# A change to a kernel

A Trainium2 kernel in raw Bass. Each change is traced through the code before it is run; then its result is given, and at the end why.

## The inputs

From the reference program:

~~~python
kernel_name = 'mk_flamingo_gated_d1_seqx_r4_21e41c'
~~~

The reference program's inputs, by name, type and shape:

~~~text
x: float32 [8, 256, 512]
ctx_2048: float32 [8, 256, 512]
g_xattn: float32 [1]
g_ffn: float32 [1]
L0_ffn_norm_w: float32 [512]
L0_ffn_gate_w: float32 [16, 512]
L0_ffn_gate_b: float32 [16]
L0_ffn_w1: float32 [16, 1024, 512]
L0_ffn_b1: float32 [16, 1024]
L0_ffn_w2: float32 [16, 512, 512]
L0_ffn_b2: float32 [16, 512]
~~~

## The kernel

This version passes the check below. Parts that the changes do not touch are left out, as marked.

~~~python
from contextlib import ExitStack
import concourse.bass as bass
from concourse import mybir
ALU = mybir.AluOpType
ACT = mybir.ActivationFunctionType
AX = mybir.AxisListType
F32 = mybir.dt.float32
F32R = mybir.dt.float32r
I32 = mybir.dt.int32
U32 = mybir.dt.uint32
P = 128
TOPK = 4
LIMIT = 7.0
ALPHA = 1.702
EPS = 1e-5
DMA = 16
PIECE = 1024
def gated_attention_moe(nc, x, ctx_k, ctx_v, gates_in, norm_w, gate_wt, gate_b, w_cat, b_cat, out):
    T, H = x.shape
    B = ctx_v.shape[0]
    S = T // B
    E = gate_b.shape[0]
    I = H
    J = S // P
    KT = H // P
    WCOLS = w_cat.shape[2]
    W1COLS = KT * 2 * I
    NP1 = W1COLS // PIECE
    NPW = WCOLS // PIECE
    BPE = T // P
    CAP = E * BPE
    MAXB = T * TOPK // P + E
    MAXG = MAXB + 4
    PAIRS = J * TOPK
    t_rows = nc.dram_tensor("t_rows", [T + P, H], F32, kind="Internal").ap()
    list_rows = nc.dram_tensor("list_rows", [P * CAP, 2], F32, kind="Internal").ap()
    with ExitStack() as ctx:
        def sb(name, shape, dt=F32, stack=ctx):
            return stack.enter_context(nc.sbuf_tensor(name, shape, dt))
        def sem(name):
            return ctx.enter_context(nc.semaphore(name))
# ... lines 42 to 59 left out
        raw = sb("raw", [P, WCOLS])
        w_hi = [sb("w_hi_even", [P, WCOLS], F32R), None]
        w_lo = [sb("w_lo_even", [P, WCOLS], F32R), None]
        bias = sb("bias", [P, 2, 3 * H])
        a = ExitStack()
        x_sb = sb("x_sb", [P, 4, J, H], F32, a)
# ... lines 66 to 71 left out
        base = sb("base", [P, J, H], F32, a)
# ... lines 73 to 109 left out
        w_hi[1] = sb("w_hi_odd", [P, WCOLS], F32R)
        w_lo[1] = sb("w_lo_odd", [P, WCOLS], F32R)
# ... lines 112 to 117 left out
        xt_hi = sb("xt_hi", [P, KT, P], F32R)
        xt_lo = sb("xt_lo", [P, KT, P], F32R)
# ... lines 120 to 127 left out
        ht_hi = sb("ht_hi", [P, KT, P], F32R)
        ht_lo = sb("ht_lo", [P, KT, P], F32R)
        y_sb = sb("y_sb", [P, H])
        y_out = sb("y_out", [P, H])
        ps = [ctx.enter_context(nc.psum_tensor(f"bank{i}", [P, 512], F32)) for i in range(7)]
        ps_s, ps_o, ps_t, ps_r = ps[0:2], ps[2:4], ps[4:6], ps[6]
        ps_a, ps_b, ps_y = ps[0], ps[1], ps[6]
        ps_x_hi, ps_x_lo = ps[2][:].bitcast(F32R), ps[3][:].bitcast(F32R)
        ps_h_hi, ps_h_lo = ps[4][:].bitcast(F32R), ps[5][:].bitcast(F32R)
# ... lines 137 to 147 left out
        x_in, k_in, v_in = sem("x_in"), sem("k_in"), sem("v_in")
# ... lines 149 to 164 left out
        pool_gate = sem("pool_gate")
        raw_in = [sem(f"raw_in{k}") for k in range(NPW)]
        bias_in = sem("bias_in")
        hi1_ready, hi2_ready = sem("hi1_ready"), sem("hi2_ready")
        lo1_ready, lo2_ready = sem("lo1_ready"), sem("lo2_ready")
        gathered = sem("gathered")
        xs_hi_ready, xs_lo_ready = sem("xs_hi_ready"), sem("xs_lo_ready")
        xt_mm, xt_hi_ready, xt_lo_ready = sem("xt_mm"), sem("xt_hi_ready"), sem("xt_lo_ready")
        a_mm, b_mm, a_read, b_read = sem("a_mm"), sem("b_mm"), sem("a_read"), sem("b_read")
        m_ready, sg_ready, hid_ready = sem("m_ready"), sem("sg_ready"), sem("hid_ready")
        hid_hi_ready, hid_lo_ready = sem("hid_hi_ready"), sem("hid_lo_ready")
        ht_mm, ht_hi_ready, ht_lo_ready = sem("ht_mm"), sem("ht_hi_ready"), sem("ht_lo_ready")
        y_mm, y_ready, yo_ready = sem("y_mm"), sem("y_ready"), sem("yo_ready")
        add_args, added = sem("add_args"), sem("added")
        x_v = x.rearrange("(b j p) h -> b p j h", j=J, p=P)
# ... lines 180 to 182 left out
        t_v = t_rows[0:T, :].rearrange("(b j p) h -> b p j h", j=J, p=P)
        def wait_past(eng, s, value):
            if not isinstance(value, int) or value > 0:
                eng.wait_ge(s, value)
        def at(view, b):
            return view[bass.ds(b, 1)].squeeze(0) if not isinstance(b, int) else view[b]
        def over_experts(eng, block, own=None):
            def inner(e, parity, start, end):
                with eng.If(start < end):
                    with eng.Fori(start, end) as before:
                        block(e, parity, before + 1, before, False)
            def expert(e, parity):
                before = eng.value_load(last_block[0:1, bass.ds(e - 1, 1)], min_val=0, max_val=MAXB)
                end = eng.value_load(last_block[0:1, bass.ds(e, 1)], min_val=0, max_val=MAXB)
                block(e, parity, before + 1, before, True)
                inner(e, parity, before + 1, end)
            end = eng.value_load(last_block[0:1, 0:1], min_val=0, max_val=MAXB)
            block(0, 0, 0, None, True)
            inner(0, 0, 0, end)
            with eng.Fori(1, E - 1, 2) as e:
                expert(e, 1)
# ... lines 204 to 208 left out
        def _(sp):
            for dst, src in ((gate_in_sb[:], gates_in.partition_broadcast(P)),
# ... lines 211 to 213 left out
                sp.dma_start(dst, src).then_inc(const_in, DMA)
            def load_raw(e, pieces):
                for k in pieces:
                    c = slice(k * PIECE, (k + 1) * PIECE)
                    sp.dma_start(raw[:, c], w_cat[bass.ds(e, 1), :, c].squeeze(0)).then_inc(raw_in[k], DMA)
            def load_bias(e, parity):
                sp.dma_start(bias[:, parity, :], b_cat[bass.ds(e, 1), :].squeeze(0).partition_broadcast(P)
                             ).then_inc(bias_in, DMA)
            def stage_a(b):
                if isinstance(b, int) and b == 0:
                    sp.dma_start(x_sb[:, 0], at(x_v, 0)).then_inc(x_in, DMA)
                    sp.dma_start(k_sb[:], at(k_v, 0)).then_inc(k_in, DMA)
                    sp.dma_start(v_sb[:], at(v_v, 0)).then_inc(v_in, DMA)
                    sp.wait_ge(x_in, DMA)
                    sp.dma_start(x_sb[:, 1], at(x_v, 1)).then_inc(x_in, DMA)
                    sp.wait_ge(pads_ready, 1)
                    sp.dma_start(list_rows.rearrange("(p c) w -> p c w", p=P), pads[:]).then_inc(pads_out, DMA)
                    sp.wait_ge(dve_const, 1)
# ... lines 232 to 234 left out
                    load_raw(0, range(NPW))
            def loads(b, x_too=True):
                if x_too:
                    sp.wait_ge(x_in, DMA * (b + 2))
                    sp.dma_start(x_sb[:, bass.ds((b + 2) % 4, 1)].squeeze(1), at(x_v, b + 2)).then_inc(x_in, DMA)
                sp.wait_ge(s_mm[KT - 1], b + 1)
                sp.dma_start(k_sb[:], at(k_v, b + 1)).then_inc(k_in, DMA)
                sp.wait_ge(o_mm[J - 1], b + 1)
                sp.dma_start(v_sb[:], at(v_v, b + 1)).then_inc(v_in, DMA)
            def stores(b):
                sp.wait_ge(base_ready, b + 1)
                sp.dma_start(at(out_v, b), base[:]).then_inc(base_out, DMA)
                sp.wait_ge(t_ready, b + 1)
                sp.dma_start(at(t_v, b), t_sb[:]).then_inc(t_out, DMA)
            stage_a(0)
            loads(0)
            with sp.Fori(0, B - 3) as b:
                stores(b)
                loads(b + 1)
            stores(B - 3)
            loads(B - 2, x_too=False)
            stores(B - 2)
            stores(B - 1)
            sp.wait_ge(list_out, DMA * PAIRS * B)
            sp.dma_start(lists[:, 0:CAP, :], list_rows.rearrange("(p c) w -> p c w", p=P)).then_inc(list_in, DMA)
            sp.wait_ge(table_ready, 1)
            load_bias(1, 1)
            sp.wait_ge(hi1_ready, 1)
            sp.wait_ge(lo1_ready, 1)
            load_raw(1, range(NP1))
            sp.wait_ge(hi2_ready, 1)
            sp.wait_ge(lo2_ready, 1)
            load_raw(1, range(NP1, NPW))
            def expert_loads(e, parity, last_prev):
                sp.wait_ge(y_ready, last_prev + 2)
                load_bias(e + 1, 1 - parity)
            def raw_loads(e):
                sp.wait_ge(hi1_ready, e + 2)
                sp.wait_ge(lo1_ready, e + 2)
                load_raw(e + 2, range(NP1))
                sp.wait_ge(hi2_ready, e + 2)
                sp.wait_ge(lo2_ready, e + 2)
                load_raw(e + 2, range(NP1, NPW))
            raw_loads(0)
            with sp.Fori(1, E - 3, 2) as e:
                for k, parity in ((0, 1), (1, 0)):
# ... lines 281 to 290 left out
        def _(pool):
# ... lines 292 to 321 left out
            def gather(g):
                if isinstance(g, int) and g == 0:
                    c = column(0)
                else:
                    c = column(g)
                    wait_past(pool, gathered, DMA * g)
                    pool.sem_inc(pool_gate, 1)
                pool.tensor_copy(gather_idx[:], lists[:, bass.ds(c, 1), 0]).then_inc(pool_own, 1)
                if not (isinstance(g, int) and g == 0):
                    wait_past(pool, xs_hi_ready, g)
                    wait_past(pool, xs_lo_ready, g)
                pool.wait_ge(pool_own, g + 1)
                pool.sem_inc(pool_gate, 1)
                pool.indirect_dma_start(
                    out=xg[:], out_offset=None, in_=t_rows,
                    in_offset=bass.IndirectOffsetOnAxis(ap=gather_idx[:], axis=0)).then_inc(gathered, DMA)
            def add_rows(g):
# ... lines 339 to 341 left out
                pool.tensor_copy(add_idx[:], lists[:, bass.ds(c, 1), 0])
                pool.tensor_copy(add_gate[:], lists[:, bass.ds(c, 1), 1]).then_inc(add_args, 1)
                pool.wait_ge(add_args, g + 1)
                pool.wait_ge(yo_ready, g + 2)
                pool.sem_inc(pool_gate, 1)
                pool.indirect_dma_start(
                    out=out, out_offset=bass.IndirectOffsetOnAxis(ap=add_idx[:], axis=0),
                    in_=y_out[:], in_offset=None, compute_op=ALU.add).then_inc(added, DMA)
            pool.tensor_copy(add_idx[:], pad_i[:]).then_inc(spare_ready, 1)
            pool.wait_ge(spare_ready, 1)
            pool.indirect_dma_start(
                out=out, out_offset=bass.IndirectOffsetOnAxis(ap=add_idx[:], axis=0),
                in_=zeros[:], in_offset=None, compute_op=ALU.add).then_inc(added, DMA)
            gather(0)
            gather(1)
            def block(e, parity, g, before, first):
                gather(g + 2)
                if before is not None:
                    add_rows(before)
            last = over_experts(pool, block)
            add_rows(last)
            pool.wait_ge(added, DMA * (last + 2))
            pool.wait_ge(gathered, DMA * (last + 3))
        @block_.scalar
        def _(act):
            act.wait_ge(const_in, 4 * DMA)
            act.activation(tanh_g[:], gate_in_sb[:], ACT.Tanh).then_inc(tanh_ready, 1)
            act.wait_ge(ident_ready, 1)
            act.activation(ident_r[:], ident[:], ACT.Copy).then_inc(ident_r_ready, 1)
            def roots(r):
                act.wait_ge(radicand_ready, r + 1)
                act.activation(root[:], radicand[:], ACT.Sqrt).then_inc(root_ready, 1)
            def sigmoids(b, ns):
                for n in ns:
                    act.wait_ge(s_mm[n], b + 1)
                    if n == 0:
                        wait_past(act, o_mm[J - 1], b)
                    act.activation(score[:, n, :], ps_s[n % 2][:], ACT.Sigmoid, scale=float(S) ** -0.5
                                   ).then_inc(s_sig[n], 1)
            def turned_out(b):
                act.wait_ge(tt_mm, b + 1)
                wait_past(act, logit_mm, b)
                for j in range(J):
                    ins = act.activation(t_t[:, j].rearrange("p k t -> p (k t)"), ps_t[j][:], ACT.Copy)
                ins.then_inc(tt_ready, 1)
            def gate_sigmoid(b):
                act.wait_ge(diff_ready, b + 1)
                act.activation(sig[:], diff[:], ACT.Sigmoid).then_inc(sig_ready, 1)
            roots(0)
            roots(1)
            sigmoids(0, range(KT))
            def round_(b):
                sigmoids(b, range(0, 2))
                roots(b + 1)
                sigmoids(b, range(2, KT))
                turned_out(b - 1)
                gate_sigmoid(b - 1)
            round_(1)
            with act.Fori(2, B) as b:
                round_(b)
            roots(B + 1)
            turned_out(B - 1)
            gate_sigmoid(B - 1)
            def split_hi(e, parity, k):
                c = slice(k * PIECE, (k + 1) * PIECE)
                act.wait_ge(raw_in[k], DMA * (e + 1))
                ins = act.activation(w_hi[parity][:, c], raw[:, c], ACT.Copy)
                if k == NP1 - 1:
                    ins.then_inc(hi1_ready, 1)
                if k == NPW - 1:
                    ins.then_inc(hi2_ready, 1)
            for k in range(NPW):
                split_hi(0, 0, k)
            act.wait_ge(table_ready, 1)
            def rows_hi(g):
                act.wait_ge(gathered, DMA * (g + 1))
                wait_past(act, xt_mm, g)
                act.activation(xs_hi[:], xg[:], ACT.Copy).then_inc(xs_hi_ready, 1)
            def rows_turned(g):
                act.wait_ge(xt_mm, g + 1)
                wait_past(act, b_mm, g)
                act.activation(xt_hi[:].rearrange("p k t -> p (k t)"), ps_x_hi, ACT.Copy).then_inc(xt_hi_ready, 1)
            act.sem_inc(ht_hi_ready, 1)
            act.sem_inc(yo_ready, 1)
            rows_hi(0)
            rows_turned(0)
            def hidden_turned(g):
                act.wait_ge(ht_mm, g + 1)
                act.activation(ht_hi[:].rearrange("p k t -> p (k t)"), ps_h_hi, ACT.Copy).then_inc(ht_hi_ready, 1)
            def scale_rows(g):
                act.wait_ge(y_ready, g + 2)
                act.wait_ge(add_args, g + 1)
                act.wait_ge(added, DMA * (g + 1))
                act.activation(y_out[:], y_sb[:], ACT.Copy, scale=add_gate[:, 0:1]).then_inc(yo_ready, 1)
            def block(e, parity, g, before, first):
                nxt = first and not (isinstance(e, int) and e == E - 1)
                rows_hi(g + 1)
                if nxt:
                    if before is not None:
                        act.wait_ge(b_mm, before + 1)
                    split_hi(e + 1, 1 - parity, 0)
                if before is not None:
                    hidden_turned(before)
                act.wait_ge(m_ready, g + 1)
                act.activation(up_s[:], up_m[:], ACT.Sigmoid, scale=ALPHA).then_inc(sg_ready, 1)
                if nxt:
                    for k in range(1, 3):
                        split_hi(e + 1, 1 - parity, k)
                rows_turned(g + 1)
                if nxt:
                    split_hi(e + 1, 1 - parity, 3)
                act.wait_ge(hid_ready, g + 1)
                act.activation(hid_hi[:], hid[:], ACT.Copy).then_inc(hid_hi_ready, 1)
                if before is not None:
                    scale_rows(before)
                if nxt:
                    if before is not None:
                        act.wait_ge(y_mm, before + 1)
                    for k in range(NP1, NPW):
                        split_hi(e + 1, 1 - parity, k)
            last = over_experts(act, block)
            hidden_turned(last)
            scale_rows(last)
        @block_.vector
        def _(dve):
            class Own:
                def __init__(self):
                    self.base, self.k = 0, 0
                def next_round(self, base):
                    self.base, self.k = base, 0
            own = Own()
            def link(ins, gate=False):
                own.k += 1
                ins.then_inc(vec, 1)
                dve.wait_ge(vec, own.base + own.k)
                if gate:
                    dve.sem_inc(dve_gate, 1)
# ... lines 479 to 501 left out
            def q_stats(b):
                dve.wait_ge(x_in, DMA * (b + 1))
                norm_stats(0, lambda j: x_of(b, j))
            def radicands():
                dve.tensor_scalar(radicand[:, 0, :], mv[:, 0, :, 1], EPS, None, ALU.add)
                link(dve.tensor_scalar(radicand[:, 1, :], mv[:, 1, :, 1], EPS, None, ALU.add))
                dve.scalar_tensor_tensor(out=radicand[:, 2, :], in0=radicand[:, 1, :], scalar=EPS,
                                         in1=mv[:, 1, :, 1], op0=ALU.mult, op1=ALU.add).then_inc(radicand_ready, 1)
            def inverses(r):
                dve.wait_ge(root_ready, r + 1)
                link(dve.reciprocal(inverse[:], root[:]))
                link(dve.tensor_tensor(rrms[:], inverse[:, 2, :], root[:, 1, :], ALU.mult))
            def q_rows(b):
                wait_past(dve, s_mm[KT - 1], b)
                for j in range(J):
                    ins = dve.tensor_scalar(q[:, j, :], x_of(b, j), mv[:, 0, j, 0:1], inverse[:, 0, j:j + 1],
                                            ALU.subtract, ALU.mult)
                ins.then_inc(q_ready, 1)
            def attended(b):
                for j in range(J):
                    dve.wait_ge(o_mm[j], b + 1)
                    ins = dve.scalar_tensor_tensor(out=x1[:, j, :], in0=ps_o[j][:], scalar=tanh_g[:, 0:1],
                                                   in1=x_of(b, j), op0=ALU.mult, op1=ALU.add)
                link(ins)
                dve.sem_inc(x1_ready, 1)
                norm_stats(1, lambda j: x1[:, j, :])
            def token_rows(b):
                for j in range(J):
                    ins = dve.tensor_scalar(z[:, j, :], x1[:, j, :], mv[:, 1, j, 0:1], inverse[:, 1, j:j + 1],
                                            ALU.subtract, ALU.mult)
                link(ins)
                wait_past(dve, t_out, DMA * b)
                wait_past(dve, tt_mm, b)
                for j in range(J):
                    ins = dve.scalar_tensor_tensor(out=t_sb[:, j, :], in0=z[:, j, :], scalar=rrms[:, j:j + 1],
                                                   in1=norm_w_bc[:], op0=ALU.mult, op1=ALU.mult)
                ins.then_inc(t_ready, 1)
                wait_past(dve, base_out, DMA * b)
                for j in range(J):
                    ins = dve.scalar_tensor_tensor(out=base[:, j, :], in0=z[:, j, :], scalar=tanh_g[:, 1:2],
                                                   in1=x1[:, j, :], op0=ALU.mult, op1=ALU.add)
                ins.then_inc(base_ready, 1)
# ... lines 544 to 592 left out
                        link(ins)
                ins.then_inc(carry_ready, 1)
            dve.wait_ge(tanh_ready, 1)
            link(dve.memset(mv[:], 1.0))
            dve.sem_inc(carry_ready, 1)
            for b in range(2):
                q_stats(b)
                radicands()
                inverses(b)
                q_rows(b)
            attended(0)
            q_stats(2)
            radicands()
            inverses(2)
            token_rows(0)
            q_rows(2)
            choose(0)
            start = own.base + own.k
            def round_(b, ahead):
                attended(b - 1)
                if ahead:
                    q_stats(b + 1)
                radicands()
                enter(b - 2)
                inverses(b + 1)
                token_rows(b - 1)
                if ahead:
                    q_rows(b + 1)
                choose(b - 1)
            links = 28
            round_(2, True)
            with dve.Fori(3, B - 1) as b:
                own.next_round(dve.snap(b * links + (start - 2 * links)))
                round_(b, True)
                assert own.k == links, own.k
            own.next_round(start + (B - 3) * links)
            round_(B - 1, False)
            round_(B, False)
            enter(B - 1)
            dve.wait_ge(count_mm, 1)
            link(dve.tensor_scalar(n_f[:], ps_r[:, 0:E], float(P - 1), None, ALU.add))
# ... lines 634 to 644 left out
            link(dve.tensor_reduce(col_g[:], passed[:, :, 0:E - 1], AX.X, ALU.add))
            link(dve.tensor_tensor(col_g[:], col_g[:], iota_g[:], ALU.add))
            dve.tensor_copy(block_col[:], col_g[:]).then_inc(table_ready, 1)
            def split_lo(e, parity, k):
                c = slice(k * PIECE, (k + 1) * PIECE)
                dve.wait_ge(raw_in[k], DMA * (e + 1))
                dve.wait_ge((hi1_ready, hi2_ready)[k >= NP1], e + 1)
                ins = dve.tensor_tensor(w_lo[parity][:, c], raw[:, c], w_hi[parity][:, c].bitcast(F32), ALU.subtract)
                if k == NP1 - 1:
                    ins.then_inc(lo1_ready, 1)
                if k == NPW - 1:
                    ins.then_inc(lo2_ready, 1)
            for k in range(NPW):
                split_lo(0, 0, k)
            dve.wait_ge(table_ready, 1)
            start_b = own.base + own.k
            links_b = 3
            def rows_lo(g):
                dve.wait_ge(xs_hi_ready, g + 1)
                dve.tensor_tensor(xs_lo[:], xg[:], xs_hi[:].bitcast(F32), ALU.subtract).then_inc(xs_lo_ready, 1)
            def rows_turned(g):
                dve.wait_ge(xt_mm, g + 1)
                wait_past(dve, b_mm, g)
                dve.tensor_copy(xt_lo[:].rearrange("p k t -> p (k t)"), ps_x_lo).then_inc(xt_lo_ready, 1)
            dve.sem_inc(ht_lo_ready, 1)
            dve.sem_inc(y_ready, 1)
            rows_lo(0)
            rows_turned(0)
            def hidden_turned(g):
                dve.wait_ge(ht_mm, g + 1)
                dve.tensor_copy(ht_lo[:].rearrange("p k t -> p (k t)"), ps_h_lo).then_inc(ht_lo_ready, 1)
            def out_rows(g, parity):
                dve.wait_ge(y_mm, g + 1)
                dve.wait_ge(yo_ready, g + 1)
                dve.tensor_tensor(y_sb[:], ps_y[:], bias[:, parity, 2 * I:], ALU.add).then_inc(y_ready, 1)
            def block(e, parity, g, before, first):
                nxt = first and not (isinstance(e, int) and e == E - 1)
                own.next_round(start_b if before is None else dve.snap(g * links_b + start_b))
                if first:
                    dve.wait_ge(bias_in, DMA * (e + 1))
                rows_lo(g + 1)
                dve.wait_ge(a_mm, g + 1)
                link(dve.tensor_tensor(up_a[:], ps_a[:], bias[:, parity, 0:I], ALU.add))
                dve.tensor_scalar(up_m[:], up_a[:], LIMIT, None, ALU.min).then_inc(m_ready, 1)
                if before is not None:
                    hidden_turned(before)
                if nxt:
                    split_lo(e + 1, 1 - parity, 0)
                dve.wait_ge(b_mm, g + 1)
                link(dve.tensor_tensor(up_b[:], ps_b[:], bias[:, parity, I:2 * I], ALU.add))
                link(dve.tensor_scalar(up_b[:], up_b[:], LIMIT, -LIMIT, ALU.min, ALU.max))
                dve.scalar_tensor_tensor(out=up_u[:], in0=up_b[:], scalar=1.0, in1=up_m[:],
                                         op0=ALU.add, op1=ALU.mult).then_inc(b_read, 1)
                rows_turned(g + 1)
                if nxt:
                    split_lo(e + 1, 1 - parity, 1)
                dve.wait_ge(sg_ready, g + 1)
                dve.wait_ge(b_read, g + 1)
                dve.tensor_tensor(hid[:], up_u[:], up_s[:], ALU.mult).then_inc(hid_ready, 1)
                if before is not None:
                    out_rows(before, 1 - parity if first else parity)
                dve.wait_ge(hid_hi_ready, g + 1)
                dve.tensor_tensor(hid_lo[:], hid[:], hid_hi[:].bitcast(F32), ALU.subtract).then_inc(hid_lo_ready, 1)
                if nxt:
                    for k in range(2, NPW):
                        split_lo(e + 1, 1 - parity, k)
            last = over_experts(dve, block)
            hidden_turned(last)
            out_rows(last, (E - 1) % 2)
        @block_.tensor
        def _(pe):
# ... lines 716 to 719 left out
            pe.wait_ge(pool_const, 3)
            def scores(b, ns):
                for n in ns:
                    if n == 0:
                        pe.wait_ge(q_ready, b + 1)
                        pe.wait_ge(k_in, DMA * (b + 1))
                    wait_past(pe, s_sig[(n + 2) % KT], b + 1 if n >= 2 else b)
                    for j in range(J):
                        ins = pe.matmul(ps_s[n % 2][:], q[:, j, n * P:(n + 1) * P], k_sb[:, j, :],
                                        start=j == 0, stop=j == J - 1)
                    ins.then_inc(s_mm[n], 1)
            def attend(b, j):
                if j == 0:
                    pe.wait_ge(v_in, DMA * (b + 1))
                    wait_past(pe, x1_ready, b)
                for n in range(KT):
                    pe.wait_ge(s_sig[n], b + 1)
                    ins = pe.matmul(ps_o[j][:], v_sb[:, n, j * P:(j + 1) * P], score[:, n, :],
                                    start=n == 0, stop=n == KT - 1)
                ins.then_inc(o_mm[j], 1)
# ... lines 740 to 764 left out
            scores(0, range(KT))
            attend(0, 0)
            attend(0, 1)
            def round_(b, with_ranks=True):
                scores(b, range(0, 2))
                if with_ranks:
                    ranks(b - 2)
                scores(b, range(2, 4))
                turn_t(b - 1)
                attend(b, 0)
                if with_ranks:
                    pe.wait_ge(entry_ready, b - 1)
                router(b - 1)
                attend(b, 1)
            round_(1, False)
            with pe.Fori(2, B) as b:
                round_(b)
# ... lines 782 to 787 left out
            pe.wait_ge(carry_ready, B + 1)
            pe.matmul(ps_r[:, 0:E], ones[:], carry[:], start=True, stop=True).then_inc(count_mm, 1)
            pe.wait_ge(table_ready, 1)
            def turn(dst_hi, dst_lo, src_hi, src_lo):
                for dst, src in ((dst_hi, src_hi), (dst_lo, src_lo)):
                    for k in range(KT):
                        c = slice(k * P, (k + 1) * P)
                        ins = pe.transpose(dst[:, c], src[:, c], ident_r[:])
                return ins
            def turn_rows(g):
                pe.wait_ge(xs_hi_ready, g + 1)
                pe.wait_ge(xs_lo_ready, g + 1)
                wait_past(pe, xt_hi_ready, g)
                wait_past(pe, xt_lo_ready, g)
                turn(ps_x_hi, ps_x_lo, xs_hi, xs_lo).then_inc(xt_mm, 1)
            def turn_hidden(g):
                pe.wait_ge(hid_hi_ready, g + 1)
                pe.wait_ge(hid_lo_ready, g + 1)
                pe.wait_ge(ht_hi_ready, g + 1)
                pe.wait_ge(ht_lo_ready, g + 1)
                turn(ps_h_hi, ps_h_lo, hid_hi, hid_lo).then_inc(ht_mm, 1)
            def product(dst, hi, lo, wh, wl, col, step):
                n = 0
                for k in range(KT):
                    c = slice(col + k * step, col + k * step + 512)
                    for lhs, rhs in ((hi, wh), (hi, wl), (lo, wh)):
                        ins = pe.matmul(dst[:], lhs[:, k, :], rhs[:, c], start=n == 0, stop=n == 3 * KT - 1)
                        n += 1
                return ins
            def down(g, parity):
                pe.wait_ge(ht_hi_ready, g + 2)
                pe.wait_ge(ht_lo_ready, g + 2)
                pe.wait_ge(y_ready, g + 1)
                product(ps_y, ht_hi, ht_lo, w_hi[parity], w_lo[parity], W1COLS, H).then_inc(y_mm, 1)
            turn_rows(0)
            def block(e, parity, g, before, first):
                if first:
                    pe.wait_ge(hi1_ready, e + 1)
                    pe.wait_ge(lo1_ready, e + 1)
                pe.wait_ge(xt_hi_ready, g + 1)
                pe.wait_ge(xt_lo_ready, g + 1)
                wait_past(pe, m_ready, g)
                product(ps_a, xt_hi, xt_lo, w_hi[parity], w_lo[parity], 0, 2 * I).then_inc(a_mm, 1)
                if before is not None:
                    turn_hidden(before)
                wait_past(pe, b_read, g)
                product(ps_b, xt_hi, xt_lo, w_hi[parity], w_lo[parity], I, 2 * I).then_inc(b_mm, 1)
                turn_rows(g + 1)
                if before is not None:
                    down(before, 1 - parity if first else parity)
                if first:
                    pe.wait_ge(hi2_ready, e + 1)
                    pe.wait_ge(lo2_ready, e + 1)
            last = over_experts(pe, block)
            turn_hidden(last)
            down(last, (E - 1) % 2)
def kernel(**inputs):
# ... lines 845 to 852 left out
    B, S, H = x.shape
    E, I2, _ = w1.shape
# ... lines 855 to 870 left out
    args = [nc.dram_tensor(k, v.shape, mybir.dt.from_np(v.dtype), kind="ExternalInput").ap()
            for k, v in arrays.items()]
    out = nc.dram_tensor("out_rows", [B * S + 128, H], F32, kind="ExternalOutput").ap()
# ... lines 874 to 877 left out
~~~

## The check

Each version is built for the chip and then run in the instruction-level simulator with its race detector on. The run must end, and the outputs must be finite and agree with the reference within bounds. A version can fail by a data race, a semaphore race, a deadlock, NaN or inf, wrong values, a read of memory that it has not written, or a refusal by the build. The simulator fills memory that was never written with NaN and refuses most reads of bytes that still belong to an earlier tile.

## Change 1, to the kernel above

~~~diff
--- before.py
+++ after.py
@@ -27,6 +27,7 @@
     W1COLS = KT * 2 * I
     NP1 = W1COLS // PIECE
     NPW = WCOLS // PIECE
+    HALF = NPW // 2
     BPE = T // P
     CAP = E * BPE
     MAXB = T * TOPK // P + E
@@ -165,15 +166,14 @@
         pool_gate = sem("pool_gate")
         raw_in = [sem(f"raw_in{k}") for k in range(NPW)]
         bias_in = sem("bias_in")
-        hi1_ready, hi2_ready = sem("hi1_ready"), sem("hi2_ready")
-        lo1_ready, lo2_ready = sem("lo1_ready"), sem("lo2_ready")
+        hi_ready, lo_ready = sem("hi_ready"), sem("lo_ready")
         gathered = sem("gathered")
         xs_hi_ready, xs_lo_ready = sem("xs_hi_ready"), sem("xs_lo_ready")
-        xt_mm, xt_hi_ready, xt_lo_ready = sem("xt_mm"), sem("xt_hi_ready"), sem("xt_lo_ready")
+        xt_mm, xt_ready = sem("xt_mm"), sem("xt_ready")
         a_mm, b_mm, a_read, b_read = sem("a_mm"), sem("b_mm"), sem("a_read"), sem("b_read")
         m_ready, sg_ready, hid_ready = sem("m_ready"), sem("sg_ready"), sem("hid_ready")
         hid_hi_ready, hid_lo_ready = sem("hid_hi_ready"), sem("hid_lo_ready")
-        ht_mm, ht_hi_ready, ht_lo_ready = sem("ht_mm"), sem("ht_hi_ready"), sem("ht_lo_ready")
+        ht_mm, ht_ready = sem("ht_mm"), sem("ht_ready")
         y_mm, y_ready, yo_ready = sem("y_mm"), sem("y_ready"), sem("yo_ready")
         add_args, added = sem("add_args"), sem("added")
         x_v = x.rearrange("(b j p) h -> b p j h", j=J, p=P)
@@ -186,18 +186,27 @@
                 eng.wait_ge(s, value)
         def at(view, b):
             return view[bass.ds(b, 1)].squeeze(0) if not isinstance(b, int) else view[b]
-        def over_experts(eng, block, own=None):
+        def over_experts(eng, block, alone=None):
             def inner(e, parity, start, end):
+                if alone is None:
+                    with eng.If(start < end):
+                        with eng.Fori(start, end) as before:
+                            block(e, parity, before + 1, before, 2)
+                    return
                 with eng.If(start < end):
-                    with eng.Fori(start, end) as before:
-                        block(e, parity, before + 1, before, False)
+                    block(e, parity, start + 1, start, 1)
+                    with eng.If(start + 1 < end):
+                        with eng.Fori(start + 1, end) as before:
+                            block(e, parity, before + 1, before, 2)
+                with eng.If(end <= start):
+                    alone(e, parity)
             def expert(e, parity):
                 before = eng.value_load(last_block[0:1, bass.ds(e - 1, 1)], min_val=0, max_val=MAXB)
                 end = eng.value_load(last_block[0:1, bass.ds(e, 1)], min_val=0, max_val=MAXB)
-                block(e, parity, before + 1, before, True)
+                block(e, parity, before + 1, before, 0)
                 inner(e, parity, before + 1, end)
             end = eng.value_load(last_block[0:1, 0:1], min_val=0, max_val=MAXB)
-            block(0, 0, 0, None, True)
+            block(0, 0, 0, None, 0)
             inner(0, 0, 0, end)
             with eng.Fori(1, E - 1, 2) as e:
                 expert(e, 1)
@@ -259,22 +268,19 @@
             sp.dma_start(lists[:, 0:CAP, :], list_rows.rearrange("(p c) w -> p c w", p=P)).then_inc(list_in, DMA)
             sp.wait_ge(table_ready, 1)
             load_bias(1, 1)
-            sp.wait_ge(hi1_ready, 1)
-            sp.wait_ge(lo1_ready, 1)
-            load_raw(1, range(NP1))
-            sp.wait_ge(hi2_ready, 1)
-            sp.wait_ge(lo2_ready, 1)
-            load_raw(1, range(NP1, NPW))
+            sp.wait_ge(gathered, 2 * DMA)
+            for k in range(NPW):
+                sp.wait_ge(hi_ready, k + 1)
+                sp.wait_ge(lo_ready, k + 1)
+                load_raw(1, [k])
             def expert_loads(e, parity, last_prev):
                 sp.wait_ge(y_ready, last_prev + 2)
                 load_bias(e + 1, 1 - parity)
             def raw_loads(e):
-                sp.wait_ge(hi1_ready, e + 2)
-                sp.wait_ge(lo1_ready, e + 2)
-                load_raw(e + 2, range(NP1))
-                sp.wait_ge(hi2_ready, e + 2)
-                sp.wait_ge(lo2_ready, e + 2)
-                load_raw(e + 2, range(NP1, NPW))
+                for k in range(NPW):
+                    sp.wait_ge(hi_ready, NPW * (e + 1) + k + 1)
+                    sp.wait_ge(lo_ready, NPW * (e + 1) + k + 1)
+                    load_raw(e + 2, [k])
             raw_loads(0)
             with sp.Fori(1, E - 3, 2) as e:
                 for k, parity in ((0, 1), (1, 0)):
@@ -354,7 +360,7 @@
                 in_=zeros[:], in_offset=None, compute_op=ALU.add).then_inc(added, DMA)
             gather(0)
             gather(1)
-            def block(e, parity, g, before, first):
+            def block(e, parity, g, before, nth):
                 gather(g + 2)
                 if before is not None:
                     add_rows(before)
@@ -368,6 +374,10 @@
             act.activation(tanh_g[:], gate_in_sb[:], ACT.Tanh).then_inc(tanh_ready, 1)
             act.wait_ge(ident_ready, 1)
             act.activation(ident_r[:], ident[:], ACT.Copy).then_inc(ident_r_ready, 1)
+            def split_hi(e, parity, k):
+                c = slice(k * PIECE, (k + 1) * PIECE)
+                act.wait_ge(raw_in[k], DMA * (e + 1))
+                act.activation(w_hi[parity][:, c], raw[:, c], ACT.Copy).then_inc(hi_ready, 1)
             def roots(r):
                 act.wait_ge(radicand_ready, r + 1)
                 act.activation(root[:], radicand[:], ACT.Sqrt).then_inc(root_ready, 1)
@@ -390,6 +400,8 @@
             roots(0)
             roots(1)
             sigmoids(0, range(KT))
+            for k in range(NPW):
+                split_hi(0, 0, k)
             def round_(b):
                 sigmoids(b, range(0, 2))
                 roots(b + 1)
@@ -402,16 +414,6 @@
             roots(B + 1)
             turned_out(B - 1)
             gate_sigmoid(B - 1)
-            def split_hi(e, parity, k):
-                c = slice(k * PIECE, (k + 1) * PIECE)
-                act.wait_ge(raw_in[k], DMA * (e + 1))
-                ins = act.activation(w_hi[parity][:, c], raw[:, c], ACT.Copy)
-                if k == NP1 - 1:
-                    ins.then_inc(hi1_ready, 1)
-                if k == NPW - 1:
-                    ins.then_inc(hi2_ready, 1)
-            for k in range(NPW):
-                split_hi(0, 0, k)
             act.wait_ge(table_ready, 1)
             def rows_hi(g):
                 act.wait_ge(gathered, DMA * (g + 1))
@@ -420,46 +422,47 @@
             def rows_turned(g):
                 act.wait_ge(xt_mm, g + 1)
                 wait_past(act, b_mm, g)
-                act.activation(xt_hi[:].rearrange("p k t -> p (k t)"), ps_x_hi, ACT.Copy).then_inc(xt_hi_ready, 1)
-            act.sem_inc(ht_hi_ready, 1)
+                act.activation(xt_hi[:].rearrange("p k t -> p (k t)"), ps_x_hi, ACT.Copy)
+                act.activation(xt_lo[:].rearrange("p k t -> p (k t)"), ps_x_lo, ACT.Copy).then_inc(xt_ready, 1)
+            act.sem_inc(ht_ready, 1)
             act.sem_inc(yo_ready, 1)
             rows_hi(0)
             rows_turned(0)
             def hidden_turned(g):
                 act.wait_ge(ht_mm, g + 1)
-                act.activation(ht_hi[:].rearrange("p k t -> p (k t)"), ps_h_hi, ACT.Copy).then_inc(ht_hi_ready, 1)
+                act.activation(ht_hi[:].rearrange("p k t -> p (k t)"), ps_h_hi, ACT.Copy)
+                act.activation(ht_lo[:].rearrange("p k t -> p (k t)"), ps_h_lo, ACT.Copy).then_inc(ht_ready, 1)
             def scale_rows(g):
                 act.wait_ge(y_ready, g + 2)
                 act.wait_ge(add_args, g + 1)
                 act.wait_ge(added, DMA * (g + 1))
                 act.activation(y_out[:], y_sb[:], ACT.Copy, scale=add_gate[:, 0:1]).then_inc(yo_ready, 1)
-            def block(e, parity, g, before, first):
-                nxt = first and not (isinstance(e, int) and e == E - 1)
+            def splits(e, pieces):
+                return [] if isinstance(e, int) and e == E - 1 else pieces
+            def block(e, parity, g, before, nth):
+                share = splits(e, (range(0, HALF), range(HALF, NPW), [])[nth])
                 rows_hi(g + 1)
-                if nxt:
-                    if before is not None:
+                for k in share[0:1]:
+                    if nth == 0 and before is not None:
                         act.wait_ge(b_mm, before + 1)
-                    split_hi(e + 1, 1 - parity, 0)
+                    split_hi(e + 1, 1 - parity, k)
                 if before is not None:
                     hidden_turned(before)
                 act.wait_ge(m_ready, g + 1)
                 act.activation(up_s[:], up_m[:], ACT.Sigmoid, scale=ALPHA).then_inc(sg_ready, 1)
-                if nxt:
-                    for k in range(1, 3):
-                        split_hi(e + 1, 1 - parity, k)
+                for k in share[1:2]:
+                    split_hi(e + 1, 1 - parity, k)
                 rows_turned(g + 1)
-                if nxt:
-                    split_hi(e + 1, 1 - parity, 3)
                 act.wait_ge(hid_ready, g + 1)
                 act.activation(hid_hi[:], hid[:], ACT.Copy).then_inc(hid_hi_ready, 1)
+                for k in share[2:]:
+                    split_hi(e + 1, 1 - parity, k)
                 if before is not None:
                     scale_rows(before)
-                if nxt:
-                    if before is not None:
-                        act.wait_ge(y_mm, before + 1)
-                    for k in range(NP1, NPW):
-                        split_hi(e + 1, 1 - parity, k)
-            last = over_experts(act, block)
+            def alone(e, parity):
+                for k in splits(e, range(HALF, NPW)):
+                    split_hi(e + 1, 1 - parity, k)
+            last = over_experts(act, block, alone)
             hidden_turned(last)
             scale_rows(last)
         @block_.vector
@@ -593,6 +596,11 @@
                         link(ins)
                 ins.then_inc(carry_ready, 1)
             dve.wait_ge(tanh_ready, 1)
+            def split_lo(e, parity, k):
+                c = slice(k * PIECE, (k + 1) * PIECE)
+                dve.wait_ge(hi_ready, NPW * e + k + 1)
+                dve.tensor_tensor(w_lo[parity][:, c], raw[:, c], w_hi[parity][:, c].bitcast(F32), ALU.subtract
+                                  ).then_inc(lo_ready, 1)
             link(dve.memset(mv[:], 1.0))
             dve.sem_inc(carry_ready, 1)
             for b in range(2):
@@ -601,33 +609,37 @@
                 inverses(b)
                 q_rows(b)
             attended(0)
-            q_stats(2)
             radicands()
             inverses(2)
             token_rows(0)
-            q_rows(2)
-            choose(0)
+            q_stats(2)
+            for k in range(NPW):
+                split_lo(0, 0, k)
             start = own.base + own.k
-            def round_(b, ahead):
+            def round_(b, q_row, q_stat, chosen_before=True):
                 attended(b - 1)
-                if ahead:
-                    q_stats(b + 1)
                 radicands()
-                enter(b - 2)
+                if chosen_before:
+                    choose(b - 2)
                 inverses(b + 1)
                 token_rows(b - 1)
-                if ahead:
+                if q_row:
                     q_rows(b + 1)
-                choose(b - 1)
+                if chosen_before:
+                    enter(b - 2)
+                if q_stat:
+                    q_stats(b + 2)
             links = 28
-            round_(2, True)
-            with dve.Fori(3, B - 1) as b:
+            round_(2, True, True)
+            with dve.Fori(3, B - 2) as b:
                 own.next_round(dve.snap(b * links + (start - 2 * links)))
-                round_(b, True)
+                round_(b, True, True)
                 assert own.k == links, own.k
-            own.next_round(start + (B - 3) * links)
-            round_(B - 1, False)
-            round_(B, False)
+            own.next_round(start + (B - 4) * links)
+            round_(B - 2, True, False)
+            round_(B - 1, False, False)
+            round_(B, False, False)
+            choose(B - 1)
             enter(B - 1)
             dve.wait_ge(count_mm, 1)
             link(dve.tensor_scalar(n_f[:], ps_r[:, 0:E], float(P - 1), None, ALU.add))
@@ -645,71 +657,50 @@
             link(dve.tensor_reduce(col_g[:], passed[:, :, 0:E - 1], AX.X, ALU.add))
             link(dve.tensor_tensor(col_g[:], col_g[:], iota_g[:], ALU.add))
             dve.tensor_copy(block_col[:], col_g[:]).then_inc(table_ready, 1)
-            def split_lo(e, parity, k):
-                c = slice(k * PIECE, (k + 1) * PIECE)
-                dve.wait_ge(raw_in[k], DMA * (e + 1))
-                dve.wait_ge((hi1_ready, hi2_ready)[k >= NP1], e + 1)
-                ins = dve.tensor_tensor(w_lo[parity][:, c], raw[:, c], w_hi[parity][:, c].bitcast(F32), ALU.subtract)
-                if k == NP1 - 1:
-                    ins.then_inc(lo1_ready, 1)
-                if k == NPW - 1:
-                    ins.then_inc(lo2_ready, 1)
-            for k in range(NPW):
-                split_lo(0, 0, k)
             dve.wait_ge(table_ready, 1)
             start_b = own.base + own.k
             links_b = 3
             def rows_lo(g):
                 dve.wait_ge(xs_hi_ready, g + 1)
                 dve.tensor_tensor(xs_lo[:], xg[:], xs_hi[:].bitcast(F32), ALU.subtract).then_inc(xs_lo_ready, 1)
-            def rows_turned(g):
-                dve.wait_ge(xt_mm, g + 1)
-                wait_past(dve, b_mm, g)
-                dve.tensor_copy(xt_lo[:].rearrange("p k t -> p (k t)"), ps_x_lo).then_inc(xt_lo_ready, 1)
-            dve.sem_inc(ht_lo_ready, 1)
-            dve.sem_inc(y_ready, 1)
             rows_lo(0)
-            rows_turned(0)
-            def hidden_turned(g):
-                dve.wait_ge(ht_mm, g + 1)
-                dve.tensor_copy(ht_lo[:].rearrange("p k t -> p (k t)"), ps_h_lo).then_inc(ht_lo_ready, 1)
             def out_rows(g, parity):
                 dve.wait_ge(y_mm, g + 1)
                 dve.wait_ge(yo_ready, g + 1)
                 dve.tensor_tensor(y_sb[:], ps_y[:], bias[:, parity, 2 * I:], ALU.add).then_inc(y_ready, 1)
-            def block(e, parity, g, before, first):
-                nxt = first and not (isinstance(e, int) and e == E - 1)
+            def splits(e, pieces):
+                return [] if isinstance(e, int) and e == E - 1 else pieces
+            def block(e, parity, g, before, nth):
+                share = splits(e, (range(0, HALF), range(HALF, NPW), [])[nth])
                 own.next_round(start_b if before is None else dve.snap(g * links_b + start_b))
-                if first:
+                if nth == 0:
                     dve.wait_ge(bias_in, DMA * (e + 1))
                 rows_lo(g + 1)
+                for k in share[0:1]:
+                    split_lo(e + 1, 1 - parity, k)
                 dve.wait_ge(a_mm, g + 1)
                 link(dve.tensor_tensor(up_a[:], ps_a[:], bias[:, parity, 0:I], ALU.add))
                 dve.tensor_scalar(up_m[:], up_a[:], LIMIT, None, ALU.min).then_inc(m_ready, 1)
-                if before is not None:
-                    hidden_turned(before)
-                if nxt:
-                    split_lo(e + 1, 1 - parity, 0)
+                for k in share[1:2]:
+                    split_lo(e + 1, 1 - parity, k)
                 dve.wait_ge(b_mm, g + 1)
                 link(dve.tensor_tensor(up_b[:], ps_b[:], bias[:, parity, I:2 * I], ALU.add))
                 link(dve.tensor_scalar(up_b[:], up_b[:], LIMIT, -LIMIT, ALU.min, ALU.max))
                 dve.scalar_tensor_tensor(out=up_u[:], in0=up_b[:], scalar=1.0, in1=up_m[:],
                                          op0=ALU.add, op1=ALU.mult).then_inc(b_read, 1)
-                rows_turned(g + 1)
-                if nxt:
-                    split_lo(e + 1, 1 - parity, 1)
                 dve.wait_ge(sg_ready, g + 1)
                 dve.wait_ge(b_read, g + 1)
                 dve.tensor_tensor(hid[:], up_u[:], up_s[:], ALU.mult).then_inc(hid_ready, 1)
                 if before is not None:
-                    out_rows(before, 1 - parity if first else parity)
+                    out_rows(before, 1 - parity if nth == 0 else parity)
                 dve.wait_ge(hid_hi_ready, g + 1)
                 dve.tensor_tensor(hid_lo[:], hid[:], hid_hi[:].bitcast(F32), ALU.subtract).then_inc(hid_lo_ready, 1)
-                if nxt:
-                    for k in range(2, NPW):
-                        split_lo(e + 1, 1 - parity, k)
-            last = over_experts(dve, block)
-            hidden_turned(last)
+                for k in share[2:]:
+                    split_lo(e + 1, 1 - parity, k)
+            def alone(e, parity):
+                for k in splits(e, range(HALF, NPW)):
+                    split_lo(e + 1, 1 - parity, k)
+            last = over_experts(dve, block, alone)
             out_rows(last, (E - 1) % 2)
         @block_.tensor
         def _(pe):
@@ -765,17 +756,16 @@
             scores(0, range(KT))
             attend(0, 0)
             attend(0, 1)
-            def round_(b, with_ranks=True):
-                scores(b, range(0, 2))
-                if with_ranks:
+            def round_(b, before=True):
+                scores(b, range(KT))
+                if before:
                     ranks(b - 2)
-                scores(b, range(2, 4))
+                attend(b, 0)
                 turn_t(b - 1)
-                attend(b, 0)
-                if with_ranks:
+                attend(b, 1)
+                if before:
                     pe.wait_ge(entry_ready, b - 1)
                 router(b - 1)
-                attend(b, 1)
             round_(1, False)
             with pe.Fori(2, B) as b:
                 round_(b)
@@ -797,14 +787,12 @@
             def turn_rows(g):
                 pe.wait_ge(xs_hi_ready, g + 1)
                 pe.wait_ge(xs_lo_ready, g + 1)
-                wait_past(pe, xt_hi_ready, g)
-                wait_past(pe, xt_lo_ready, g)
+                wait_past(pe, xt_ready, g)
                 turn(ps_x_hi, ps_x_lo, xs_hi, xs_lo).then_inc(xt_mm, 1)
             def turn_hidden(g):
                 pe.wait_ge(hid_hi_ready, g + 1)
                 pe.wait_ge(hid_lo_ready, g + 1)
-                pe.wait_ge(ht_hi_ready, g + 1)
-                pe.wait_ge(ht_lo_ready, g + 1)
+                pe.wait_ge(ht_ready, g + 1)
                 turn(ps_h_hi, ps_h_lo, hid_hi, hid_lo).then_inc(ht_mm, 1)
             def product(dst, hi, lo, wh, wl, col, step):
                 n = 0
@@ -815,17 +803,15 @@
                         n += 1
                 return ins
             def down(g, parity):
-                pe.wait_ge(ht_hi_ready, g + 2)
-                pe.wait_ge(ht_lo_ready, g + 2)
+                pe.wait_ge(ht_ready, g + 2)
                 pe.wait_ge(y_ready, g + 1)
                 product(ps_y, ht_hi, ht_lo, w_hi[parity], w_lo[parity], W1COLS, H).then_inc(y_mm, 1)
             turn_rows(0)
-            def block(e, parity, g, before, first):
-                if first:
-                    pe.wait_ge(hi1_ready, e + 1)
-                    pe.wait_ge(lo1_ready, e + 1)
-                pe.wait_ge(xt_hi_ready, g + 1)
-                pe.wait_ge(xt_lo_ready, g + 1)
+            def block(e, parity, g, before, nth):
+                if nth == 0:
+                    pe.wait_ge(hi_ready, NPW * e + NP1)
+                    pe.wait_ge(lo_ready, NPW * e + NP1)
+                pe.wait_ge(xt_ready, g + 1)
                 wait_past(pe, m_ready, g)
                 product(ps_a, xt_hi, xt_lo, w_hi[parity], w_lo[parity], 0, 2 * I).then_inc(a_mm, 1)
                 if before is not None:
@@ -834,10 +820,10 @@
                 product(ps_b, xt_hi, xt_lo, w_hi[parity], w_lo[parity], I, 2 * I).then_inc(b_mm, 1)
                 turn_rows(g + 1)
                 if before is not None:
-                    down(before, 1 - parity if first else parity)
-                if first:
-                    pe.wait_ge(hi2_ready, e + 1)
-                    pe.wait_ge(lo2_ready, e + 1)
+                    down(before, 1 - parity if nth == 0 else parity)
+                if nth == 0:
+                    pe.wait_ge(hi_ready, NPW * (e + 1))
+                    pe.wait_ge(lo_ready, NPW * (e + 1))
             last = over_experts(pe, block)
             turn_hidden(last)
             down(last, (E - 1) % 2)
~~~

### Trace

1. Hunks, in the diff's order.
   - `HALF = NPW // 2` is added.
   - The semaphore pairs `hi1/hi2`, `lo1/lo2`, `xt_hi/xt_lo` and `ht_hi/ht_lo` collapse into `hi_ready`, `lo_ready`, `xt_ready` and `ht_ready`.
   - `over_experts` gains `alone` and a block number `nth` of 0, 1 or 2.
   - SP reloads `raw` piece by piece and first waits for `gathered` at 2*DMA.
   - Pool renames one parameter.
   - ACT moves the expert-0 `split_hi` after `sigmoids(0)`, takes over the copies into `xt_lo` and `ht_lo`, and deals pieces over blocks 0 and 1.
   - DVE moves the expert-0 `split_lo` into stage A, reorders the preamble and `round_`, and shortens the `Fori` to 3..B-3. It also drops `rows_turned`, `hidden_turned` and two `sem_inc` lines.
   - PE reorders `round_` (scores, ranks, attend, turn_t, router) and waits on the merged semaphores.

2. Piece counts. With `I = H`, KT = 4 and 512-column banks, W1COLS = 4*2*512 = 4096 and NP1 = 4. The old pieces `range(1, 3)` and 3 were the rest of the first part, which agrees. `down` reads 4*512 further columns, so WCOLS is 6144 if nothing else is packed, giving NPW = 6 and HALF = 3. For expert e, piece k is ready at `NPW * e + k + 1`. PE waits for `NPW * e + NP1`, which is 4 for expert 0: pieces 0..3. The numbers agree.

3. Does the moved `split_lo` read `raw` before it lands? It now waits only on `hi_ready`. ACT increments that after `act.wait_ge(raw_in[k], DMA * (e + 1))` and after its own read of the piece, so the load is ordered through ACT. SP reloads piece k only after both `hi_ready` and `lo_ready`. This closes.

4. Are the w2 pieces of the other-parity buffer overwritten while `down` still reads them? Pieces 3..5 come in block 1 or in `alone`. ACT has by then passed `scale_rows(before)` in block 0, whose `y_ready` wait is meant to follow `y_mm`. The order holds if the `y_ready` counts are right; step 8 returns to them.

5. DVE preamble, counted by `q_ready`. Each `q_rows` ends with `ins.then_inc(q_ready, 1)`. The loop `for b in range(2)` runs `q_rows(0)` and `q_rows(1)`, so `q_ready` reaches 2. After `attended(0)` come `radicands()`, `inverses(2)`, `token_rows(0)`, `q_stats(2)` and the six `split_lo` calls. The old `q_rows(2)` is deleted here. Does a round supply it? `round_(2, True, True)` calls `q_rows(b + 1)`, which is `q_rows(3)`. No printed call produces rows for 2. `q_stats(3)` is also gone, since round 2 calls `q_stats(b + 2)` = `q_stats(4)`.

6. Can the machine get past this point? PE `round_(1)` runs `scores(1)` with `pe.wait_ge(q_ready, b + 1)` = 2, which is met. It then does `attend(1, 0)`, `turn_t(0)`, `attend(1, 1)` and `router(0)`. `x1_ready` is 1 from `attended(0)`, and `token_rows(0)` supplies the token rows. The internals of `turn_t` and `router` are partly left out, but they add no `q_rows` call.
   - PE `round_(2)` starts with `scores(2, ...)` and needs `q_ready` at 3. The value is 2.
   - ACT `round_(1)` can complete `roots(2)` from the preamble's third `radicand_ready`. In `round_(2)`, `sigmoids(2, range(0, 2))` waits `s_mm[0]` at 3, which only `scores(2)` gives. `roots(3)` stands behind it on the same in-order stream.
   - DVE `round_(2)` runs `attended(1)`, then `radicands()` and `choose(0)`. `inverses(3)` then waits `root_ready` at 4, but ACT has made 3 increments (roots 0, 1, 2). DVE stops there, before its `q_rows(3)`.
   
   The ring is PE on `q_ready`, ACT on `s_mm[0]`, DVE on `root_ready`. If `choose(0)` blocks earlier, DVE still never reaches `q_rows`.

7. Could a different arrival order break the ring? Even without the `root_ready` wait, `q_rows(3)` begins with `wait_past(dve, s_mm[KT - 1], 3)`, which needs `scores(2)` complete. That again needs a third `q_ready`. As a total over the kernel, `q_rows` runs 2 + (B-3) = B-1 times for rounds 2..B-2, while `scores(B - 1)` asks for B. No schedule meets this. In the old code the preamble's `q_rows(2)` brought `q_ready` to 3 before round 2, and rounds 2..B-2 then gave 3..B-1, for B in all.

8. The `y_ready` counts from step 4. The deleted DVE lines include `dve.sem_inc(y_ready, 1)`, and no added line restores it. `down(0)` still waits `y_ready` at 1. `out_rows(0)` is the first increment left, and it waits `y_mm` at 1, which comes from `down(0)`. `scale_rows(g)` still asks for g + 2 and SP for `last_prev + 2`. The old counts fit exactly one seed, so a second ring sits in the expert phase, later than the first. By contrast `ht_ready` and `yo_ready` keep their seeds, on ACT.

9. The `xt_lo` and `ht_lo` copies on ACT. ScalarE may read PSUM and write SBUF. The two copies run back to back, and only the second increments `xt_ready` or `ht_ready`. The Trainium skill's PSUM page says the ScalarE queue is strict FIFO, so the increment on the later copy covers the earlier one in queue order.

10. Link numbering and build checks. The loop body keeps the same calls: attended, radicands, choose, inverses, token_rows, q_rows, enter, q_stats. Each appears once, so 28 links remain and the assert should hold. Before `round_(B - 2)`, B-4 full rounds have run, matching `start + (B - 4) * links`. The old `start` included `choose(0)`; the new one is taken after its removal, so the base is consistent.

11. Does a race come before the stop? In the preamble, `q_stats(2)` overwrites `mv[:, 0]` after `q_rows(1)` on the same engine, behind the `vec` waits of the `link` calls in between, and waits `x_in` at 3*DMA; SP's `loads(0)` supplies x 2. `w_hi_even` and `w_lo_even` lie outside the scoped stack `a`, so the early splits do not alias its buffers. The bodies of `norm_stats` and `choose` are partly left out, but nothing printed before round 2 leaves an access unordered.

12. Ranking. The missing `q_rows(2)` stops PE, ACT and DVE at round 2 on every schedule. The missing `y_ready` seed would stop the expert phase too, but it is not reached. Both faults are waits that can never be met, so the forecast is a deadlock, first met in stage A on `q_ready`.

Verdict before the run: it deadlocks (chance of passing: 2 in 100).

### Result

The version deadlocked.

~~~text
DeadlockException: Deadlock detected!
simulate(): machine quiescent with 9 timeline(s) still parked — deadlock:
  Core 0: DVE waits for ACT, ACT waits for PE, PE waits for DVE.
  The program has branches, so an instruction said to be still to come may never run.
  Core 0: DVE is stuck at I-2052 (Reciprocal, kernel.py:515): root_ready (Sem118) is 3 and must be >= 4. ACT I-1332 (Activation, kernel.py:383) would add 1, but comes 5 instructions after I-1325, where ACT is stuck; 1 more instruction would add to it.
  Core 0: ACT is stuck at I-1325 (EventSemaphore, just before kernel.py:389): s_mm0 (Sem120) is 2 and must be >= 3. PE I-3422 (Matmult, kernel.py:719) would add 1, but comes 3 instructions after I-3418, where PE is stuck.
  Core 0: PE is stuck at I-3418 (RegisterAlu, just before kernel.py:719): q_ready (Sem119) is 2 and must be >= 3. DVE I-2068 (TensorScalarPtr, kernel.py:520) would add 1, but comes 10 instructions after I-2052, where DVE is stuck; 2 more instructions would add to it.
  Core 0: PL is stuck at I-410 (EventSemaphore, just before kernel.py:313): entry_ready (Sem143) is 0 and must be >= 1. DVE I-2100 (TensorCopy, kernel.py:591) would add 1, but comes 27 instructions after I-2052, where DVE is stuck; 5 more instructions would add to it.
  Core 0: SP is stuck at I-4264 (FusedRegOps, just be
~~~

## Trying a fix

Step 5 found it: PE's q_ready is 2, not 3, while ACT waits for s_mm0 at 3 and DVE for root_ready at 4. Rows 2 need statistics 2 before the third `radicands()`, and round 2 needs statistics 3. Step 8's `y_ready` seed must return too.

~~~diff
--- before.py
+++ after.py
@@ -610,8 +610,10 @@
                 q_rows(b)
             attended(0)
+            q_stats(2)
             radicands()
             inverses(2)
             token_rows(0)
-            q_stats(2)
+            q_rows(2)
+            q_stats(3)
             for k in range(NPW):
                 split_lo(0, 0, k)
@@ -664,4 +666,5 @@
                 dve.wait_ge(xs_hi_ready, g + 1)
                 dve.tensor_tensor(xs_lo[:], xg[:], xs_hi[:].bitcast(F32), ALU.subtract).then_inc(xs_lo_ready, 1)
+            dve.sem_inc(y_ready, 1)
             rows_lo(0)
             def out_rows(g, parity):
~~~

`q_ready` reaches 3 before round 2 and B in all. `q_stats(3)` can finish because `token_rows(0)` releases SP's fourth x load. `start` is taken afterwards, so the extra links shift its base correctly, and the loop still has 28. The seed restores the old `y_ready` counts. The remaining risk lies in the moved `choose` and `enter`, whose bodies are partly left out, and in the expert phase, which the first run never reached. Chance of passing: 85 in 100.

The patched version passed the check.

The run confirms that both the stage A ring and the missing `y_ready` seed are gone; the patched version was not run on a chip. The patch cures both and keeps the later `choose` and the early splits. It gives up only one reordering: `q_stats(2)` again precedes `radicands()`. No run tested the `y_ready` line, the moved `q_stats(2)` or the added `q_stats(3)` alone. The forecast's remaining doubt rested on the partly left-out bodies of `choose` and `enter` and on the expert phase, which the first run never reached.

## Why change 1 failed

The deciding rule comes from the code: a wait above every increment that can precede it never ends. The preamble's `q_rows(2)` and the `dve.sem_inc(y_ready, 1)` seed kept both counts reachable before the change. The Trainium skill's page on debugging hangs names unsatisfiable semaphore waits as a cause of hangs, so a chip would hang too (not run).

The trace in hindsight. The forecast of a deadlock was right, and steps 5 and 6 decided it.

Step 6 left `choose(0)` open; DVE stopped after it, at the Reciprocal. Step 8's second fault, the lost `y_ready` seed, was never reached in the first run, and the patched version restores `dve.sem_inc(y_ready, 1)`.

One consequence went unnoted: with `q_stats(3)` gone, `q_rows(3)` would have used the statistics of `q_stats(2)` (not run).

Step 2's piece count assumes `WCOLS`; steps 6, 10 and 11 rest partly on left-out bodies.

To carry over. When a software-pipelined preamble is reordered and calls move into the round, list the indices each producer now covers, preamble plus every round, and compare their count with the consumer's waits; check that each dropped semaphore seed is still issued somewhere.
